# A change to a kernel

A Trainium2 kernel in raw Bass. Each change is traced through the code before it is run; then its result is given, and at the end why.

## The inputs

From the reference program:

~~~python
kernel_name = 'mk_prb_d1_jaxref_r8_b8db9f'
~~~

The reference program's inputs, by name, type and shape:

~~~text
L0_attn_x: float32 [4, 512, 256]
L0_attn_Wq: float32 [256, 256]
L0_attn_Wk: float32 [256, 16]
L0_attn_Wv: float32 [256, 16]
L0_attn_Wo: float32 [256, 256]
L0_attn_bo: float32 [256]
L0_ffn_router_w: float32 [256, 64]
L0_ffn_router_bias: float32 [64]
L0_ffn_wg: float32 [64, 256, 64]
L0_ffn_wu: float32 [64, 256, 64]
L0_ffn_wd: float32 [64, 64, 256]
L0_ffn_swg: float32 [2, 256, 256]
L0_ffn_swu: float32 [2, 256, 256]
L0_ffn_swd: float32 [2, 256, 256]
~~~

## The kernel

This version passes the check below. Parts that the changes do not touch are left out, as marked.

~~~python
import itertools
from contextlib import ExitStack
import numpy as np
import concourse.bass as bass
from concourse import mybir
B, L, D = 4, 512, 256
H, HD = 16, 16
ROT = HD // 4
WINDOW = 64
ROPE_BASE = 10000.0
MASKED = -1.0e9
E, F, TOPK = 64, 64, 4
S, HS = 2, 256
P = 128
NT = B * L // P
TPB = L // P
NC = D // P
QB = P // WINDOW
NBLK = NT * TOPK + E - 1
GS = 4
NGRP = -(-NBLK // GS)
NQK = (H + 1) * HD
NPROJ = NQK + HD + E
FC = S * HS // P
QPARTS = (0, 0, 0, 1, 1, 2)
KPARTS = (0, 1, 2, 0, 1, 0)
SROWS = len(QPARTS) * HD
MROWS = 2
QROWS = 16
EDGE = QROWS - 1
NQG = P // QROWS
NEAR = WINDOW + EDGE
KROWS = SROWS + MROWS + 2 * EDGE
GT = 4
WE = 2 * NC * F
EPS = 1e-5
LIFT = 2.0 ** 14
BEYOND, TAKEN = 3.0e38, -3.0e38
def layout_constants():
# ... lines 40 to 44 left out
    f32 = {
# ... lines 46 to 48 left out
        "ends": np.tile(P * np.arange(E), (P, 1)),
        "row": P * part[:, None],
    }
    b16 = {
# ... lines 53 to 55 left out
        "ramp": np.tile(np.arange(P), (P, 1)),
# ... lines 57 to 62 left out
    sees = np.tile(sees.reshape(2 * EDGE, 1, QROWS), (1, NQG * H, 1)).reshape(2 * EDGE, NQG * H * QROWS)
# ... lines 64 to 83 left out
SEMAPHORES = (
# ... lines 85 to 93 left out
def columns(t, widths):
    r, o = {}, 0
    for n, w in widths.items():
        r[n] = t[:, o:o + w]
        o += w
    return r
class Region:
    def __init__(self, t):
        self.t, self.o = t, 0
    def take(self, n, dt=mybir.dt.float32):
        wide = dt in (mybir.dt.float32, mybir.dt.int32, mybir.dt.uint32)
        words = n if wide else n // 2
        v = self.t[:, self.o:self.o + words]
        self.o += words
        assert self.o <= self.t.shape[1], (self.o, self.t.shape)
        return v if dt == mybir.dt.float32 else v.bitcast(dt)
def build(nc, x, Wq, Wk, Wv, Wo, bo, router_w, router_bias, wg, wu, wd, swg, swu, swd, c32, c16, edges, w32, w16, out):
    f32, bf16, f16 = mybir.dt.float32, mybir.dt.bfloat16, mybir.dt.float16
    i32, u32 = mybir.dt.int32, mybir.dt.uint32
    ALU, ACT, AX = mybir.AluOpType, mybir.ActivationFunctionType, mybir.AxisListType
    ctx = ExitStack()
    s = {n: ctx.enter_context(nc.semaphore("s_" + n)) for n in SEMAPHORES}
    def sb(name, shape, dt=f32):
        return ctx.enter_context(nc.sbuf_tensor(name, shape, dt))
    def in_steps(v, *dims):
        return bass.AP(v.tensor, v.offset, [list(v.ap[0])] + [list(d) for d in dims])
    psum = ctx.enter_context(nc.psum_tensor("bank", [P, 8 * 512], f32))
    bank = [psum[:, i * 512:(i + 1) * 512] for i in range(8)]
# ... lines 122 to 133 left out
    base_d = nc.dram_tensor("base_d", (NT, P, D), f32, kind="Internal").ap()
    xs_d = nc.dram_tensor("xs_d", (NT * P * TOPK, D), f32, kind="Internal").ap()
    y_d = nc.dram_tensor("y_d", (NBLK * P, D), f32, kind="Internal").ap()
# ... lines 137 to 151 left out
    EG = 8
    GW = EG * WE
    x_b = x.rearrange("b (t p) d -> b p t d", p=P)
    xio = Region(wall[:, 6 * GW:])
    x_in = [xio.take(TPB * D).rearrange("p (t d) -> p t d", d=D) for _ in range(B)]
# ... lines 157 to 159 left out
    VW = 2 * HD
# ... lines 161 to 171 left out
    SCORES_AT = ar.o // D
    NQ = 3
# ... lines 174 to 183 left out
    last_negmaxT = ar.take(2 * P, bf16)
    wo_sb = ar.take(NC * D).rearrange("p (c d) -> p c d", c=NC)
    rt = Region(wdn)
    logit = rt.take(NT * E).rearrange("p (t e) -> p t e", e=E)
# ... lines 188 to 199 left out
    NX, NW = 8, 4
# ... lines 201 to 205 left out
    OTHER_DOWN = NT * TOPK // GS + 1
# ... lines 207 to 213 left out
    PICKS_AT = NT - 2
    aTb = yb[1][:, 0, :].rearrange("p (c n) -> p c n", c=NC)
    ob = [yb[1][:, 1 + i, :] for i in range(2)]
    XB = NT * TOPK
    x_half = [xall[:, c * P:] for c in range(NC)]
    wall_v = wall[:, :].rearrange("p (e n) -> p e n", n=WE)
    wdn_v = wdn[:, :].rearrange("p (e d) -> p e d", d=P)
    GN = GT * P
# ... lines 222 to 224 left out
    LATE_AT = af.o // D + E - 1
    acc = af.take(NT * D).rearrange("p (t d) -> p t d", t=NT)
    ACC_AT = af.o // D + E - 1
# ... lines 228 to 230 left out
    out_t = out.rearrange("b (t p) d -> (b t) p d", p=P)
    small_bank = bank[6]
    small16 = small_bank[:, :].bitcast(bf16)
    rows = lambda w: w.rearrange("(p c) n -> p c n", c=NC)
    PER_T = QB * 2
    LOADS = {"wproj": 3 * 16, "wsh": 2 * S * 16, "wo": 4 * 16, "w": 2 * NC * 16, "wdn": 2 * 16}
    XT = lambda T: (T + 1) * PER_T
    last_fill = 1 + 2 + 2
    NHID = NT // GT * FC
    def shared_units():
        for i in range(NHID):
            yield "hidden", i
            if FC <= i < NHID - 2:
                yield "project", i - FC
        for T in range(NHID - 2 - FC, NT):
            yield "project", T
    gate_bank = lambda i: bank[(0, 1, 3)[i % 3]]
    up_bank = lambda i: bank[(4, 2, 7)[i % 3]]
    shared_bank = lambda T: bank[5 + T % 2][:, 0:D]
    FETCH_FIRST = 4
    SUM_FIRST = (10, 11, 12)
    FIRST = 10
    ROUTE = ((1, 1, 1), (1, 0, 1))
    route_at = lambda T: ROUTE[T] if T < len(ROUTE) else (0, 0, 2 - T % 2 if T < 12 else 1)
    EXPERT_ROW, EXPONENTS, BIAS_AT = 13, 4, 18
    SCATTERED_AT = lambda T: 6 if T in (NT - 4, NT - 3) else 4
    NORM = ((0,), (1,), (2, 3))
    on_act = lambda T: T % TPB >= TPB // 2
    ready = lambda T: (s["normed_act" if on_act(T) else "normed"], T // TPB * (TPB // 2) + T % (TPB // 2) + 1)
    AHEAD = (2,)
    LATE_TILES = (((3,), (), (4, 5), (6,)), ((7,), (), (), (8,))) + tuple(((), (), (t,), ()) for t in range(9, NT))
    late_tile = lambda T, i: LATE_TILES[T][i] if T < len(LATE_TILES) else ()
    proj_bank = lambda T: bank[5 if T in (4, 6) else 7]
    KVR = P
    KV_AT = 2
    kvr_of = lambda T: psum[:, KV_AT * 512 + T * KVR:KV_AT * 512 + (T + 1) * KVR]
    kvr_of_tiles = lambda lo, hi: psum[:, KV_AT * 512 + lo * KVR:KV_AT * 512 + hi * KVR].rearrange("p (t n) -> p t n", n=KVR)
    BUSY = 18
    in_group = lambda G: range(G * GS, min((G + 1) * GS, NBLK))
    up_bank_of = lambda G: bank[1 + G % 2]
    y_banks = lambda G: ((bank[3], bank[5]), (bank[6], bank[7]))[G % 2]
    turn_bank = lambda b: bank[4 * (b % 2)]
    turned = lambda b: (s["gT_dve"] if b % 2 == 0 else s["gT_out"], b // 2 + 1)
    turns_of = lambda G: [[b for b in range(4 * G + 6 + 2 * k, 4 * G + 8 + 2 * k) if b < XB] for k in range(2)]
    stack_bank = lambda T: bank[4 if T else 7]
    def tensor(pe):
        small_reader = []
        wide_reader = []
        def wide_free():
            if wide_reader:
                sem, n = wide_reader[-1]
                pe.wait_ge(sem, n)
        def small_free():
            if small_reader:
                sem, n = small_reader[-1]
                pe.wait_ge(sem, n)
        def transpose_x(T):
            b, t = divmod(T, TPB)
            if T == 0:
                pe.wait_ge(s["c32"], 16)
            sem, n = ready(T)
            pe.wait_ge(sem, n)
            if T >= 2:
                pe.wait_ge(s["xT_out"], T - 1)
            pe.transpose(bank[T % 2][:, 0:P], x_n[b][:, t, 0::NC], ident)
            pe.transpose(bank[T % 2][:, P:2 * P], x_n[b][:, t, 1::NC], ident).then_inc(s["x_T"], 1)
        def keys_and_logits(T):
            if T == 0:
                pe.wait_ge(s["router"], 16)
                pe.wait_ge(s["wproj"], LOADS["wproj"])
            pe.wait_ge(s["xT_out"], T + 1)
            for c in range(NC):
                ins = pe.matmul(kvr_of(T)[:, 0:2 * HD + E], xnT[:, c, T * P:(T + 1) * P], wproj[:, c, H * HD:],
                                start=c == 0, stop=c == NC - 1)
            ins.then_inc(s["kvr"], 1)
        def kvr_read():
            pe.wait_ge(s["biased"], 2)
            pe.wait_ge(s["logit"], 2)
            pe.wait_ge(s["kv_out"], B)
        def busy():
            pe.wait_ge(s["fill"], 1)
            for _ in range(BUSY):
                pe.matmul(bank[4][0:SROWS, 0:5 * SROWS].rearrange("p (t n) -> p t n", n=SROWS), ktok[:, 0, 0:SROWS],
                          ktok[:, 0:5, 0:SROWS], start=True, stop=True)
        def project(T):
            if T == 4:
                kvr_read()
            if proj_bank(T) is bank[7]:
                wide_free()
                wide_reader.append((s["proj_q"], T + 1))
            elif T == 6:
                pe.wait_ge(s["proj_q"], 5)
            for c in range(NC):
                ins = pe.matmul(proj_bank(T)[:, 0:H * HD], xnT[:, c, T * P:(T + 1) * P], wproj[:, c, 0:H * HD],
                                start=c == 0, stop=c == NC - 1)
            ins.then_inc(s["proj"], 1)
        def stack(T, i):
            if T == 0 and i == 0:
                pe.wait_ge(s["c16"], 16)
                pe.wait_ge(s["fill"], 1 + 2)
            if i == 0:
                pe.wait_ge(s["q_left"], 2 * T + 2)
            if T == 0 and i == 0:
                wide_free()
                wide_reader.append((s["q_out"], 2))
            if T == 1 and i == 0:
                kvr_read()
            if T or i:
                pe.wait_ge(s["q_out"], 2 * T + i)
            o = stack_bank(T)[:, :].bitcast(bf16).rearrange("p (h n) -> p h n", n=P)
            for h in range(8):
                ins = pe.transpose(o[0:SROWS + MROWS, h, :], qrow[T % 2][:, 8 * i + h, :], identb)
            ins.then_inc(s["q_T"], 1)
        def stack_k(T):
            pe.wait_ge(s["k_split"], T // TPB + 1)
            small_free()
            pe.transpose(small16[0:SROWS + MROWS, 0:P], ktok[:, T, :], identb).then_inc(s["k_T"], 1)
            small_reader.append((s["k_out"], T + 1))
        def maxima(T, w):
            if w == 0:
                pe.wait_ge(s["k_near"], T + 1)
                pe.wait_ge(s["q_out"], 2 * T + 2)
            if T == 0 and w == 0:
                pe.wait_ge(s["edges"], 3 * 16)
            for e in range(2):
                n = PER_T * T + 2 * w + e
                if n >= 2:
                    pe.wait_ge(s["max"], n - 1)
                for i in range(4):
                    u, g = 4 * w + 2 * e + i // 2, i % 2
                    at = u % 4 * QROWS + 1
                    ins = pe.matmul(bank[e][:, i * NEAR:(i + 1) * NEAR],
                                    qS[0:KROWS, T % NQ, u, 8 * g:8 * g + 8, :].rearrange("p h q -> p (h q)"),
                                    kN[0:KROWS, near_of(T), u, at:at + NEAR], start=True, stop=True)
                ins.then_inc(s["by_query"], 1)
        def place(T):
            pe.wait_ge(s["mpart"], 2 * T + 2)
            small_free()
            maxima_of = negmax[T % 2].rearrange("p m n -> p (m n)")
            if T < NT - 1:
                pe.transpose(small16[0:MROWS * H, 0:P], maxima_of, identb).then_inc(s["max_T"], 1)
            else:
                for g in range(2):
                    ins = pe.transpose(small16[0:MROWS * NQG, g * P:(g + 1) * P], maxima_of[:, g::2], identb)
                ins.then_inc(s["max_T"], 1)
            small_reader.append((s["max_out"], T + 1))
        def scores(T, w, e):
            n = PER_T * T + 2 * w + e
            if w == 0 and e == 0:
                pe.wait_ge(s[f"placed{T % 2}"], (T // 2 + 1) * MROWS * 16)
            if n == 0:
                pe.wait_ge(s["rank_read"], 2)
            if n >= 2:
                pe.wait_ge(s["exp"], n - 1)
            for i in range(2):
                u = 4 * w + 2 * e + i
                ins = pe.matmul(bank[2 + e][:, i * 256:(i + 1) * 256], kN[0:KROWS, near_of(T), u, :],
                                qS[0:KROWS, T % NQ, u, :, :].rearrange("p h q -> p (h q)"), start=True, stop=True)
            ins.then_inc(s["by_key"], 1)
        def last_scores(w):
            T = NT - 1
            for e in range(2):
                pe.wait_ge(s["exp"], PER_T * T + 2 * w + e - 1)
                for i in range(2):
                    u = 4 * w + 2 * e + i
                    pe.matmul(bank[2 + e][:, i * 256:(i + 1) * 256], kN[0:KROWS, near_of(T), u, :],
                              qS[0:KROWS, T % NQ, u, :, :].rearrange("p h q -> p (h q)"), start=i == 0, stop=False,
                              skip_group_check=True)
        def last_maxima(w):
            if w == 0:
                pe.wait_ge(s["max_out"], NT)
                pe.wait_ge(s["picks"], 16)
            for e in range(2):
                for i in range(2):
                    u = 4 * w + 2 * e + i
                    ins = pe.matmul(bank[2 + e][:, i * 256:(i + 1) * 256], picks[:, u, :], last_negmaxT[0:MROWS * NQG, :],
                                    start=False, stop=i == 1, skip_group_check=True)
                ins.then_inc(s["by_key"], 1)
        def weigh(T, w):
            n = QB * T + w
            pe.wait_ge(s["exp"], 2 * n + 2)
            if w == 1:
                v = v0[:, T, :]
            else:
                v = v1[:, T, :]
                if T % TPB == 0:
                    pe.wait_ge(s[f"v1_{T // TPB}"], 32)
                if T:
                    pe.wait_ge(s["o_out"], T)
                else:
                    pe.wait_ge(s["proj_q"], 2 * TPB - 1)
                    pe.wait_ge(s["kv_out"], B)
            by_head = probs[n % 2].rearrange("p (u h q) -> p u h q", u=4, h=H)
            for j in range(4):
                ins = pe.matmul(bank[5][32 * j:32 * j + 32, w * 256:(w + 1) * 256], v,
                                by_head[:, :, 4 * j:4 * j + 4, :].rearrange("p u h q -> p u (h q)"), start=True, stop=True)
            ins.then_inc(s["weighted"], 1)
        def tokens(T):
            pe.wait_ge(s["o_out"], T + 1)
            small_free()
            for g in range(4):
                ins = pe.transpose(small_bank[:, g * P:(g + 1) * P], oT[:, g, :], ident)
            ins.then_inc(s["o_T"], 1)
            small_reader.append((s["a_tok"], T + 1))
        def attention(T):
            pe.wait_ge(s["a_tok"], T + 1)
            for c in range(NC):
                ins = pe.transpose(small_bank[:, c * P:(c + 1) * P], a_tok[:, c * P:(c + 1) * P], ident)
            ins.then_inc(s["a_T"], 1)
            small_reader.append((s["aT"], T + 1))
        def project_out(T):
            if T == 0:
                pe.wait_ge(s["wo"], LOADS["wo"])
            pe.wait_ge(s["aT"], T + 1)
            wide_free()
            for c in range(NC):
                ins = pe.matmul(bank[7][:, 0:D], aTb[:, c, :], wo_sb[:, c, :], start=c == 0, stop=c == NC - 1)
            ins.then_inc(s["attended"], 1)
            wide_reader.append((s["with_x"], T + 1))
        def totals():
            small_free()
            for i in range(2):
                pe.wait_ge(s["member"], i + 1)
                for t in range(8):
                    ins = pe.matmul(small_bank[:, i * E:(i + 1) * E], k16["ones"], member[:, 8 * i + t, :],
                                    start=t == 0, stop=t == 7)
            ins.then_inc(s["totals"], 1)
            small_reader.append((s["totals_read"], 1))
        def rank(i):
            pe.wait_ge(s["biased"], 1)
            pe.wait_ge(s["logit"], 1)
            pe.wait_ge(s["kv_out"], 2)
            pe.wait_ge(s["member"], i + 1)
            here = member[:, 8 * i:8 * i + 8, :]
            ranks = bank[2 + i][:, :].rearrange("p (t e) -> p t e", e=E)
            pe.matmul(ranks, k16["before"], here, start=True, stop=False, skip_group_check=True)
            for t in range(7):
                pe.matmul(ranks[:, t + 1:, :], k16["ones"], member[:, 8 * i + t, :].unsqueeze(1).to_broadcast([P, 7 - t, E]),
                          start=False, stop=False, skip_group_check=True)
            pe.matmul(ranks, k16["lift"], here, start=False, stop=True, skip_group_check=True).then_inc(s["ranked"], 1)
        def expert_row():
            pe.wait_ge(s["diag"], 1)
            wide_free()
            pe.matmul(bank[7][:, 0:P], onesf, diag, start=True, stop=True).then_inc(s["expert_row"], 1)
            wide_reader.append((s["expert_read"], 1))
        def hidden(i, half):
            g, k = divmod(i, FC)
# ... lines 478 to 508 left out
        def turn(b):
            pe.wait_ge(s[f"xrow{b % NX}"], (b // NX + 1) * 16)
            if b >= 2:
                sem, n = turned(b - 2)
                pe.wait_ge(sem, n)
            elif b == 0:
                pe.wait_ge(s["max"], XT(NT - 1))
            else:
                pe.wait_ge(s["q_out"], 2 * NT)
            o = turn_bank(b)
            for c in range(NC):
                ins = pe.transpose(o[:, c * P:(c + 1) * P], xrow[b % NX][:, c::NC], ident)
            ins.then_inc(s["g_T"], 1)
        def turns(lo, hi):
            for b in range(lo, hi):
                turn(b)
        block_reg = [[ctx.enter_context(pe.register(f"block{n}_{i}")) for i in range(GS)] for n in range(2)]
        def find(G):
            if G == 0:
                pe.wait_ge(s["wslice"], 1)
            pe.load(block_reg[G % 2], wslice[0:1, 2, G * GS:(G + 1) * GS])
# ... lines 530 to 542 left out
        def ups(G):
            for i in in_group(G):
                up(i)
        def down(G):
# ... lines 547 to 549 left out
            if G == 1:
                pe.wait_ge(s["aT"], NT)
                pe.wait_ge(s["with_x"], NT)
            pe.wait_ge(s["h"], G + 1)
            pe.wait_ge(s["down_weights"], in_group(G).stop)
# ... lines 555 to 566 left out
        for T in range(NT):
# ... lines 568 to 572 left out
            if T == 12:
                stack(0, 0)
            if T == 13:
                stack_k(0)
            if T == 14:
                stack(0, 1)
        keys_and_logits(NT - 1)
        for t in AHEAD:
            project(t)
        stack_k(1)
        for T in range(NT):
            maxima(T, 0)
            for t in late_tile(T, 0):
                project(t)
            if T + 1 < NT:
                stack(T + 1, 0)
            for t in late_tile(T, 1):
                project(t)
            if T > 1:
                tokens(T - 2)
            maxima(T, 1)
            for t in late_tile(T, 2):
                project(t)
            if T == 0:
                totals()
                for i in range(2):
                    rank(i)
            if T:
                scores(T - 1, 0, 0)
                scores(T - 1, 0, 1)
            if T > 1:
                attention(T - 2)
            if T + 1 < NT:
                stack(T + 1, 1)
            if T:
                scores(T - 1, 1, 0)
                scores(T - 1, 1, 1)
            for t in late_tile(T, 3):
                project(t)
            place(T)
            if 0 < T < NT - 1:
                weigh(T - 1, 0)
                weigh(T - 1, 1)
            if T == EXPERT_ROW:
                expert_row()
            if T + 2 < NT:
                stack_k(T + 2)
            if 1 < T < NT - 1:
                project_out(T - 2)
        weigh(NT - 2, 0)
        last_scores(0)
        last_maxima(0)
        weigh(NT - 2, 1)
        project_out(NT - 3)
        turns(0, 2)
        last_scores(1)
        last_maxima(1)
        tokens(NT - 2)
        weigh(NT - 1, 0)
        turns(2, 4)
        weigh(NT - 1, 1)
        attention(NT - 2)
        turns(4, 6)
        project_out(NT - 2)
        tokens(NT - 1)
        find(0)
        up(0)
        up(1)
        turns(6, 8)
        up(2)
        up(3)
# ... lines 644 to 646 left out
        for G in range(1, NGRP + 1):
# ... lines 648 to 662 left out
            for b in turns_of(G)[1]:
                turn(b)
        pe.wait_ge(s["with_x"], NT)
        shared()
    def scalar(act):
        act.dma_start(cf[:, :], c32).then_inc(s["c32"], 16)
        act.dma_start(wproj[:, :, NQK + HD:], rows(router_w)).then_inc(s["router"], 16)
        def root(n):
            ts = slice(NORM[n][0] * TPB, (NORM[n][-1] + 1) * TPB)
            act.wait_ge(s["var"], n + 1)
            act.activation(newt[:, ts], var[:, ts], ACT.Sqrt).then_inc(s["root"], 1)
        def normalize(T):
            b, t = divmod(T, TPB)
            n = min(b, 2)
            act.wait_ge(s["scaled"], 2 * n + 2)
            act.activation(x_n[b][:, t, :], x_in[b][:, t, :], ACT.Identity, bias=newt[:, T:T + 1],
                           scale=rstd[:, T:T + 1]).then_inc(s["normed_act"], 1)
        def copy_xT(T):
            act.wait_ge(s["x_T"], T + 1)
            act.activation(xnT[:, :, T * P:(T + 1) * P], bank[T % 2][:, 0:D].rearrange("p (c n) -> p c n", c=NC),
                           ACT.Copy).then_inc(s["xT_out"], 1)
        def copy_q(T):
            act.wait_ge(s["proj"], T + 1)
            act.activation(qkv[:, T, 0:H * HD], proj_bank(T)[:, 0:H * HD], ACT.Copy, scale=0.5).then_inc(s["proj_q"], 1)
        def copy_kv(b):
            ts = slice(b * TPB, (b + 1) * TPB)
            act.wait_ge(s["kvr"], ts.stop)
            act.activation(qkv[:, ts, H * HD:NQK + HD], kvr_of_tiles(ts.start, ts.stop)[:, :, 0:2 * HD], ACT.Copy,
                           scale=0.5).then_inc(s["kv_out"], 1)
        def copy_logits(i):
            act.wait_ge(s["biased"], i + 1)
            act.activation(logit[:, 8 * i:8 * i + 8, :], kvr_of_tiles(8 * i, 8 * i + 8)[:, :, 2 * HD:2 * HD + E],
                           ACT.Copy).then_inc(s["logit"], 1)
        def cast(T, part):
            q, qt = qk[:, T, 0:H, :], qtok[T % 2]
            n, first = QPARTS.count(part), QPARTS.index(part)
            if part == 0:
                if T >= 2:
                    act.wait_ge(s["q_T"], 2 * (T - 2) + 2)
                act.wait_ge(s["roped"], T + 1)
            else:
                act.wait_ge(s["q_left"], 2 * T + 1)
            source = q if part == 0 else rest
            act.activation(qt[:, :, first:first + n, :], source.unsqueeze(2).to_broadcast([P, H, n, HD]),
                           ACT.Copy).then_inc(s["q_part"], 1)
        def stack(T, i):
            act.wait_ge(s["q_T"], 2 * T + i + 1)
            if T >= NQ and i == 0:
                act.wait_ge(s["by_key"], XT(T - NQ))
            o = stack_bank(T)[:, :].bitcast(bf16).rearrange("p (h n) -> p h n", n=P)
            act.activation(qS[0:SROWS + MROWS, T % NQ, :, 8 * i:8 * i + 8, :].rearrange("p u h q -> p h u q"),
                           o[0:SROWS + MROWS].rearrange("p h (u q) -> p h u q", u=NQG), ACT.Copy).then_inc(s["q_out"], 1)
        def scores(T, w, e):
            n = QB * T + w
            if n >= 2 and e == 0:
                act.wait_ge(s["weighted"], n - 1)
            act.wait_ge(s["by_key"], 2 * n + e + 1)
            act.activation(probs[n % 2][:, e * 512:(e + 1) * 512], bank[2 + e][:, :], ACT.Exp).then_inc(s["exp"], 1)
        def attention(T):
            act.wait_ge(s["a_T"], T + 1)
            if T:
                act.wait_ge(s["attended"], T)
            act.activation(aTb, small_bank[:, 0:D].rearrange("p (c n) -> p c n", c=NC), ACT.Copy).then_inc(s["aT"], 1)
        def exponents():
            act.wait_ge(s["shifted"], 1)
            act.activation(expo, expo, ACT.Exp).then_inc(s["expo"], 1)
        def shared():
            for i in range(NHID):
                act.wait_ge(s["shared"], i + 1)
                if i >= 2:
                    act.wait_ge(s["ah"], i - 1)
                act.activation(th[i % 2], gate_bank(i), ACT.Tanh, scale=0.5).then_inc(s["th"], 1)
        def turn(b):
            if b == 1:
                act.wait_ge(s["q_left"], 2 * NT)
                act.wait_ge(s["weighted"], QB * (NT - 2))
            elif b == FIRST + 1:
                act.wait_ge(s["k_T"], NT)
                act.wait_ge(s["q_T"], 2 * NT)
                act.wait_ge(s["proj"], NT)
                act.wait_ge(s["weighted"], QB * NT)
            elif b in (SCORES_AT, SCORES_AT + 1):
                act.wait_ge(s["by_key"], XT(NT - 1))
                act.wait_ge(s["a_T"], NT)
                act.wait_ge(s["attended"], NT)
            act.wait_ge(s["g_T"], b + 1)
            act.activation(xall[:, b * D:(b + 1) * D], turn_bank(b)[:, 0:D], ACT.Copy).then_inc(s["gT_out"], 1)
        def silu(G):
            n = len(in_group(G)) * P
            act.wait_ge(s["up"], in_group(G).stop)
            if G:
                act.wait_ge(s["h"], G)
            act.activation(sg[0:F, 0:n], up_bank_of(G)[0:F, 0:n], ACT.Silu).then_inc(s["silu"], 1)
        def copy_y(G):
            n = len(in_group(G))
            act.wait_ge(s["down"], 2 * (G + 1))
            if G == 1:
                act.wait_ge(s["base_stored0"], NT // 2 * 16)
                act.wait_ge(s["base_stored1"], NT // 2 * 16)
            if G >= 2:
                act.wait_ge(s[f"y{G % 2}"], G // 2 * 16)
            for half, o in enumerate(y_banks(G)[0:2 if G < NGRP - 2 else 1]):
                act.activation(yb[G % 2][:, 0:n, half * P:(half + 1) * P], o[:, 0:n * P].rearrange("p (j d) -> p j d", d=P),
                               ACT.Copy).then_inc(s["y_out"], 1)
# ... lines 767 to 771 left out
        for T in range(NT):
# ... lines 773 to 794 left out
            if T == 13:
                stack(0, 0)
            if T == 14:
                cast(1, 1)
            if T == 15:
                stack(0, 1)
        copy_kv(B - 1)
        copy_logits(0)
        copy_q(AHEAD[0])
        copy_logits(1)
        for T in range(NT):
            for t in late_tile(T, 0):
                copy_q(t)
            if T + 2 < NT:
                cast(T + 2, 0)
            if T + 1 < NT:
                stack(T + 1, 0)
            for t in late_tile(T, 1):
                copy_q(t)
            if T + 2 < NT:
                cast(T + 2, 1)
            for t in late_tile(T, 2):
                copy_q(t)
            if T:
                scores(T - 1, 0, 0)
            if T > 1:
                attention(T - 2)
            if T:
                scores(T - 1, 0, 1)
                scores(T - 1, 1, 0)
                scores(T - 1, 1, 1)
            for t in late_tile(T, 3):
                copy_q(t)
            if T + 1 < NT:
                stack(T + 1, 1)
            if T == 0:
                act.wait_ge(s["c32"], 16)
                act.activation(unread[:, :], ident[:, 0:1], ACT.Exp)
            if T == EXPONENTS:
                exponents()
        scores(NT - 1, 0, 0)
        scores(NT - 1, 0, 1)
        turn(1)
        scores(NT - 1, 1, 0)
        scores(NT - 1, 1, 1)
        turn(3)
        attention(NT - 2)
        turn(5)
        act.activation(unread[:, :], ident[:, 0:1], ACT.Silu)
        turn(7)
        silu(0)
        attention(NT - 1)
        turn(9)
# ... lines 848 to 861 left out
    def vector(dve):
        rs_n = [0]
        def rs(ins):
            rs_n[0] += 1
            ins.then_inc(s["rs"], 1)
            dve.wait_ge(s["rs"], rs_n[0])
        def statistics(b, tiles):
            dve.wait_ge(s[f"x{b}"], 16)
            for t in tiles:
                dve.bn_stats(stats[:, b % 2 * TPB + t, :], x_in[b][:, t, :]).then_inc(s["stats"], 1)
        def moments(b):
            for t in range(TPB):
                dve.wait_ge(s["stats"], b * TPB + t + 1)
                dve.bn_aggr(mv[:, b * TPB + t, :], stats[:, b % 2 * TPB + t, :]).then_inc(s["moments"], 1)
        def variance(n):
            ts = slice(NORM[n][0] * TPB, (NORM[n][-1] + 1) * TPB)
            dve.wait_ge(s["moments"], ts.stop)
            dve.tensor_scalar(var[:, ts], mv[:, ts, 1], EPS, None, ALU.add).then_inc(s["var"], 1)
        def scale(n):
            ts = slice(NORM[n][0] * TPB, (NORM[n][-1] + 1) * TPB)
            dve.wait_ge(s["root"], n + 1)
            rs(dve.reciprocal(rstd[:, ts], newt[:, ts]))
            rs(dve.tensor_tensor(newt[:, ts], rstd[:, ts], rstd[:, ts], ALU.mult))
            rs(dve.tensor_tensor(newt[:, ts], newt[:, ts], var[:, ts], ALU.mult))
            rs(dve.tensor_scalar(newt[:, ts], newt[:, ts], -0.5, 1.5, ALU.mult, ALU.add))
            dve.tensor_tensor(rstd[:, ts], rstd[:, ts], newt[:, ts], ALU.mult).then_inc(s["scaled"], 1)
            dve.wait_ge(s["scaled"], 2 * n + 1)
            dve.scalar_tensor_tensor(newt[:, ts], mv[:, ts, 0], -1.0, rstd[:, ts], ALU.mult, ALU.mult).then_inc(s["scaled"], 1)
        def normalize(b, n):
            dve.wait_ge(s["scaled"], 2 * n + 1)
            for t in range(TPB // 2):
                T = b * TPB + t
                dve.tensor_scalar(x_n[b][:, t, :], x_in[b][:, t, :], mv[:, T, 0:1], rstd[:, T:T + 1],
                                  ALU.subtract, ALU.mult).then_inc(s["normed"], 1)
        def stack(T):
            dve.wait_ge(s["k_T"], T + 1)
            if T == 0:
                dve.wait_ge(s["fill"], last_fill)
            else:
                dve.wait_ge(s["k_near"], T)
            dve.tensor_copy(kS[0:SROWS + MROWS, T % 2, WINDOW:], small16[0:SROWS + MROWS, 0:P])
            dve.tensor_copy(kS[0:SROWS + MROWS, (T + 1) % 2, 0:WINDOW],
                            small16[0:SROWS + MROWS, P - WINDOW:P]).then_inc(s["k_out"], 1)
        def near(T):
            there = [t for t in range(T) if near_of(t) == near_of(T)]
            if there:
                dve.wait_ge(s["by_key"], XT(there[-1]))
            dve.wait_ge(s["k_out"], T + 1)
            to, of = kN[0:SROWS + MROWS, near_of(T)], kS[0:SROWS + MROWS, T % 2, :]
            n = WINDOW // QROWS
            dve.tensor_copy(in_steps(to, (n * P, QB), (P + QROWS, n), (1, NEAR + 1)),
                            in_steps(of, (WINDOW, QB), (QROWS, n), (1, NEAR + 1))).then_inc(s["k_near"], 1)
        def leave(T, part):
            q, qt = qk[:, T, 0:H, :], qtok[T % 2]
            dve.wait_ge(s["q_part"], 2 * T + part + 1)
            if part:
                dve.wait_ge(s["q_left"], 2 * T + 1)
            dve.tensor_tensor(qt[:, :, QPARTS.index(2), :] if part else rest, rest if part else q,
                              qt[:, :, QPARTS.index(part), :], ALU.subtract).then_inc(s["q_left"], 1)
        def maxima(T, w):
            for e in range(2):
                dve.wait_ge(s["by_query"], PER_T * T + 2 * w + e + 1)
                dve.tensor_reduce(maxf[T % 2][:, w * 8 + 4 * e:w * 8 + 4 * e + 4],
                                  bank[e][:, 0:4 * NEAR].rearrange("p (g n) -> p g n", g=4), AX.X, ALU.max,
                                  negate=True).then_inc(s["max"], 1)
        def split(T):
            m, f = negmax[T % 2], maxf[T % 2]
            dve.wait_ge(s["max"], XT(T))
            if T >= 2:
                dve.wait_ge(s["max_T"], T - 1)
            dve.tensor_copy(m[:, 0, :], f).then_inc(s["mpart"], 1)
            dve.wait_ge(s["mpart"], 2 * T + 1)
            dve.tensor_tensor(m[:, 1, :], f, m[:, 0, :], ALU.subtract).then_inc(s["mpart"], 1)
        def place(T):
            dve.wait_ge(s["max_T"], T + 1)
            if T >= 2:
                dve.wait_ge(s[f"placed{T % 2}"], T // 2 * MROWS * 16)
            if T < NT - 1:
                dve.tensor_copy(negmaxT[T % 2][0:MROWS * H, :], small16[0:MROWS * H, 0:P]).then_inc(s["max_out"], 1)
            else:
                dve.tensor_copy(last_negmaxT[0:MROWS * NQG, :], small16[0:MROWS * NQG, 0:2 * P]).then_inc(s["max_out"], 1)
        def output(T):
            dve.wait_ge(s["weighted"], QB * T + 2)
            if T:
                dve.wait_ge(s["o_T"], T)
            dve.tensor_copy(oT.rearrange("p g (a q) -> p a g q", q=QROWS),
                            bank[5][:, :].rearrange("p (a g q) -> p a g q", g=4, q=QROWS)).then_inc(s["o_out"], 1)
        def tokens(T):
            o = small_bank[:, :].rearrange("p (j c) -> p j c", c=2 * HD)
            dve.wait_ge(s["o_T"], T + 1)
            if T:
                dve.wait_ge(s["a_T"], T)
            dve.reciprocal(rden.unsqueeze(2), o[:, :, HD:HD + 1]).then_inc(s["rden"], 1)
            dve.wait_ge(s["rden"], T + 1)
            dve.tensor_tensor(a_tok.rearrange("p (j c) -> p j c", c=HD), o[:, :, 0:HD],
                              rden.unsqueeze(2).to_broadcast([P, H, HD]), ALU.mult).then_inc(s["a_tok"], 1)
        def add_x(T):
            b, t = divmod(T, TPB)
            dve.wait_ge(s["attended"], T + 1)
            if T >= 2:
                dve.wait_ge(s[f"base_stored{T % 2}"], T // 2 * 16)
            dve.tensor_tensor(ob[T % 2], bank[7][:, 0:D], x_in[b][:, t, :], ALU.add).then_inc(s["with_x"], 1)
        def turn(b):
            if b == 0:
                dve.wait_ge(s["q_part"], 2 * NT)
                dve.wait_ge(s["k_T"], NT)
                dve.wait_ge(s["weighted"], QB * (NT - 2))
            elif b == FIRST:
                dve.wait_ge(s["q_T"], 2 * NT)
                dve.wait_ge(s["proj"], NT)
                dve.wait_ge(s["weighted"], QB * NT)
            elif b in (SCORES_AT, SCORES_AT + 1):
                dve.wait_ge(s["by_key"], XT(NT - 1))
                dve.wait_ge(s["a_T"], NT)
                dve.wait_ge(s["attended"], NT)
            dve.wait_ge(s["g_T"], b + 1)
            dve.tensor_copy(xall[:, b * D:(b + 1) * D], turn_bank(b)[:, 0:D]).then_inc(s["gT_dve"], 1)
        route_n = [0]
        def chain(ins):
            route_n[0] += 1
            ins.then_inc(s["route"], 1)
            dve.wait_ge(s["route"], route_n[0])
        over_k = lambda v: v.unsqueeze(2).to_broadcast([P, NT, TOPK])
        def routing():
            dve.wait_ge(s["bias"], 16)
            dve.wait_ge(s["c32"], 16)
            dve.wait_ge(s["c16"], 16)
            chain(dve.memset(biased[:, :, E:], BEYOND))
            for i in range(2):
# ... lines 991 to 993 left out
                dve.tensor_tensor(biased[:, ts, 0:E], kvr_of_tiles(ts.start, ts.stop)[:, :, 2 * HD:2 * HD + E],
                                  bias_sb[:, :].unsqueeze(1).to_broadcast([P, 8, E]), ALU.add).then_inc(s["biased"], 1)
                dve.wait_ge(s["biased"], i + 1)
                for t in range(8 * i, 8 * i + 8):
# ... lines 998 to 1010 left out
            dve.memset(cmp, 1.0)
            chain(dve.tensor_tensor(total, starts[:, 0, :], starts[:, 1, :], ALU.add))
            chain(dve.tensor_tensor_scan(ends, cmp, total, 0.0, ALU.mult, ALU.add))
            chain(dve.tensor_tensor(total, ends, total, ALU.subtract))
            chain(dve.tensor_tensor(starts[:, 1, :], starts[:, 0, :], total, ALU.add))
            chain(dve.tensor_copy(starts[:, 0, :], total))
            yield
            for i in range(2):
                ts = slice(8 * i, 8 * i + 8)
                dve.wait_ge(s["ranked"], i + 1)
                dve.tensor_tensor(lifted[:, ts, :], bank[2 + i][:, :].rearrange("p (t e) -> p t e", e=E),
                                  starts[:, i, :].unsqueeze(1).to_broadcast([P, 8, E]), ALU.add).then_inc(s["rank_read"], 1)
                dve.wait_ge(s["rank_read"], i + 1)
                for t in range(8 * i, 8 * i + 8):
                    ins = dve.max(pos8[:, t, :], lifted[:, t, :])
                chain(ins)
                dve.tensor_scalar(slot_i[:, ts, :], pos8[:, ts, 0:TOPK], -LIFT, None, ALU.add).then_inc(s["slots"], 1)
                yield
            chain(dve.scalar_tensor_tensor(ends, ends, 1.0, k32["ends"], ALU.max, ALU.add))
            chain(dve.tensor_scalar(cmp, ends, k32["row"], None, ALU.is_le))
            chain(dve.tensor_reduce(blk_expert, cmp, AX.X, ALU.add))
            chain(dve.tensor_scalar(blk_expert, blk_expert, float(E - 1), None, ALU.min))
            chain(dve.tensor_scalar(diag, ident, blk_expert, None, ALU.mult))
# ... lines 1034 to 1048 left out
            dve.scalar_tensor_tensor(y_row[:, :, :], expert, float(P), pos8[:, :, 0:TOPK], ALU.mult,
                                     ALU.add).then_inc(s["rows"], 1)
            yield
            dve.wait_ge(s["expo"], 1)
# ... lines 1053 to 1080 left out
            dve.wait_ge(s["diag"], 1)
            dve.tensor_copy(erow, bank[7][:, 0:P]).then_inc(s["expert_read"], 1)
            dve.wait_ge(s["expert_read"], 1)
            chain(dve.tensor_scalar(wslice[0:1, 0, :], erow[0:1, :], float(WE), None, ALU.mult))
# ... lines 1085 to 1089 left out
        def hidden(G):
            n = len(in_group(G)) * P
            dve.wait_ge(s["silu"], G + 1)
            if G >= 2:
                dve.wait_ge(s["down"], 2 * (G - 1))
            for half in (slice(0, F), slice(F, P)):
                ins = dve.tensor_tensor(hT[G % 2][half, 0:n], up_bank_of(G)[F:P, 0:n], sg[0:F, 0:n], ALU.mult)
            ins.then_inc(s["h"], 1)
        def copy_last_y(G):
            n = len(in_group(G))
            dve.wait_ge(s["down"], 2 * (G + 1))
            dve.wait_ge(s[f"y{G % 2}"], G // 2 * 16)
            dve.tensor_copy(yb[G % 2][:, 0:n, P:2 * P], y_banks(G)[1][:, 0:n * P].rearrange("p (j d) -> p j d", d=P)).then_inc(s["y_out_dve"], 1)
        def shared_hidden(i):
            g, k = divmod(i, FC)
            dve.wait_ge(s["th"], i + 1)
            if i >= 2:
                dve.wait_ge(s["hs"], i - 1)
            dve.scalar_tensor_tensor(ah[i % 2], th[i % 2], 1.0, gate_bank(i), ALU.add, ALU.mult).then_inc(s["ah"], 1)
            dve.wait_ge(s["ah"], i + 1)
            if k == 0 and g >= 2:
                dve.wait_ge(s["projected"], (g - 1) * GT)
            dve.scalar_tensor_tensor(hs[g % 2][:, k, :], ah[i % 2], 0.5, up_bank(i), ALU.mult, ALU.mult).then_inc(s["hs"], 1)
        def add_bias(b):
            dve.wait_ge(s["bo"], 16)
            dve.wait_ge(s[f"acc{b}"], 16)
            a = acc[:, b * TPB:(b + 1) * TPB, :]
            dve.tensor_tensor(a, a, bo_late.unsqueeze(1).to_broadcast([P, TPB, D]), ALU.add).then_inc(s["with_bo"], 1)
        def add_shared(T):
            dve.wait_ge(s["with_bo"], T // TPB + 1)
            if T in SUM_FIRST:
                dve.wait_ge(s["sum"], TOPK * (T + 1))
            dve.wait_ge(s["projected"], T + 1)
            dve.tensor_tensor(acc[:, T, :], acc[:, T, :], shared_bank(T), ALU.add).then_inc(s["based"], 1)
        def sum_up(T):
            a = acc[:, T, :]
# ... lines 1126 to 1131 left out
            for k in range(TOPK):
# ... lines 1133 to 1136 left out
                dve.scalar_tensor_tensor(a, yk[:, T, k, :], gate[:, T, k:k + 1], a, ALU.mult,
                                         ALU.add).then_inc(s["sum"], 1)
        every = range(TPB)
        statistics(0, every)
# ... lines 1141 to 1152 left out
        moments(2)
        statistics(3, every)
        moments(3)
        variance(2)
        scale(2)
        normalize(2, 2)
        normalize(3, 2)
        leave(0, 0)
        leave(0, 1)
        route = routing()
        next(route)
        leave(1, 0)
        next(route)
        stack(0)
        near(0)
        leave(1, 1)
        next(route)
        for T in range(NT):
            steps = route_at(T)
            if T + 1 < NT:
                stack(T + 1)
            maxima(T, 0)
            if T + 2 < NT:
                leave(T + 2, 0)
            if T > 2:
                add_x(T - 3)
            if T > 1:
                tokens(T - 2)
            for _ in range(steps[0]):
                next(route, None)
            maxima(T, 1)
            split(T)
            for _ in range(steps[1]):
                next(route, None)
            if T + 2 < NT:
                leave(T + 2, 1)
            place(T)
            for _ in range(steps[2]):
                next(route, None)
            if T + 1 < NT:
                near(T + 1)
            if T:
                output(T - 1)
        turn(0)
        add_x(NT - 3)
        tokens(NT - 2)
        turn(2)
        output(NT - 1)
        turn(4)
        add_x(NT - 2)
        tokens(NT - 1)
        turn(6)
        hidden(0)
        turn(8)
        for G in range(1, NGRP + 1):
            if G == 1:
                add_x(NT - 1)
            for b in turns_of(G)[0][:1]:
                turn(b)
            if G == NGRP - 1:
                copy_last_y(G - 1)
            if G < NGRP:
# ... lines 1215 to 1239 left out
    def gpsimd(pool):
# ... lines 1241 to 1251 left out
        def prep(ins):
            prep_n[0] += 1
            ins.then_inc(s["prep"], 1)
            pool.wait_ge(s["prep"], prep_n[0])
        def prepare_k(b):
# ... lines 1257 to 1266 left out
            pool.tensor_tensor(x1, krope[0], krope[1], ALU.subtract)
            prep(pool.tensor_tensor(x2, krope[2], krope[3], ALU.add))
            parts = ktok[:, ts, 0:SROWS].rearrange("p t (i d) -> p t i d", d=HD)
            twice = lambda v: v.unsqueeze(2).to_broadcast([P, TPB, 2, HD])
# ... lines 1271 to 1276 left out
        def rotate(T):
# ... lines 1278 to 1289 left out
            yield
            pool.tensor_tensor(x12[:, :, 1], rope[0][:, :, 1], rope[1][:, :, 0], ALU.add).then_inc(s["roped"], 1)
            yield
        def scatter():
            pool.wait_ge(s["normed"], NT // 2)
            pool.wait_ge(s["normed_act"], NT // 2)
            for T in range(NT):
                b, t = divmod(T, TPB)
                pool.wait_ge(s["slots"], T // (NT // 2) + 1)
                for k in range(TOPK):
                    pool.indirect_dma_start(out=xs_d, out_offset=bass.IndirectOffsetOnAxis(ap=slot_i[:, T, k:k + 1], axis=0),
                                            in_=x_n[b][:, t, :], in_offset=None).then_inc(s["scattered"], 16)
                    yield
        expert_reg, down_reg = [[[ctx.enter_context(pool.register(f"{what}{n}_{i}")) for i in range(GS)] for n in range(2)]
                                for what in ("expert", "down")]
        def find_expert(G):
            pool.load(expert_reg[G % 2], wslice[0:1, 0, G * GS:(G + 1) * GS])
        def find_down(G):
            pool.load(down_reg[G % 2], wslice[0:1, 1, G * GS:(G + 1) * GS])
# ... lines 1309 to 1341 left out
        def rotate_whole(T):
            for _ in rotate(T):
                pass
# ... lines 1345 to 1353 left out
        for T in range(NT):
# ... lines 1355 to 1377 left out
        def fetch(T, k, of):
            pool.indirect_dma_start(out=yk[:, T, k, :], out_offset=None, in_=of,
                                    in_offset=bass.IndirectOffsetOnAxis(ap=y_row[:, T, k:k + 1], axis=0)
                                    ).then_inc(s[f"fetched{T}" if T < NT - 1 else f"last_fetched{k}"], 16)
        pool.wait_ge(s["y0"], NGRP // 2 * 16)
        for T in range(FETCH_FIRST):
            fetch(T, TOPK - 1, y_d[0:(NGRP - 1) * GS * P])
        pool.wait_ge(s["y1"], NGRP // 2 * 16)
        for T in range(NT):
# ... lines 1387 to 1390 left out
    def sync(sp):
        def load_x(b):
            sp.dma_start(x_in[b], x_b[b]).then_inc(s[f"x{b}"], 16)
        def load_experts(groups):
            for i in groups:
                for half in range(2):
                    es = slice(i * EG + half * EG // 2, i * EG + (half + 1) * EG // 2)
                    for g, w in enumerate((wg, wu)):
                        sp.dma_start(wall_v[:, es, g * NC * F:(g + 1) * NC * F],
                                     w[es].rearrange("e (p c) f -> p e (c f)", c=NC)).then_inc(s[f"w{i}"], 16)
                        yield
# ... lines 1402 to 1420 left out
        for g in range(4):
            r = g % 2 * 4 * HD
            sp.dma_start(wo_sb[r:r + 4 * HD, g // 2, :], heads[g]).then_inc(s["wo"], 16)
        for _ in load_experts(range(2)):
            pass
        sp.wait_ge(s["v_fill"], 3)
        def load_v1(b):
            ts = slice(b * TPB, (b + 1) * TPB)
            sp.wait_ge(s["kv_out"], b + 1)
            sp.dma_start(v1[WINDOW:P, ts, 0:HD], v0[0:WINDOW, ts, 0:HD]).then_inc(s[f"v1_{b}"], 16)
            sp.dma_start(v1[0:WINDOW, b * TPB + 1:(b + 1) * TPB, 0:HD],
                         v0[WINDOW:P, b * TPB:(b + 1) * TPB - 1, 0:HD]).then_inc(s[f"v1_{b}"], 16)
        def load_down(groups):
            for j in groups:
                es = slice(j * EG, (j + 1) * EG)
                if j == E // EG - 2:
                    sp.wait_ge(s["by_key"], XT(NT - 1))
                for h in range(2):
                    sp.dma_start(wdn_v[h * F:(h + 1) * F, es],
                                 wd[es, :, h * P:(h + 1) * P].rearrange("e f d -> f e d")).then_inc(s[f"wdn{j}"], 16)
                    yield
        def place(T):
            sp.wait_ge(s["max_out"], T + 1)
            if T >= NQ:
                sp.wait_ge(s["by_key"], XT(T - NQ))
            for i in range(MROWS):
                dst = qS[SROWS + i:SROWS + i + 1, T % NQ, :, :, :].rearrange("o u (g h) q -> o (u g) (h q)", g=2)
                sp.dma_start(dst, negmaxT[T % 2][i * H:(i + 1) * H, :]).then_inc(s[f"placed{T % 2}"], 16)
        def store_base(T):
            sp.wait_ge(s["with_x"], T + 1)
            sp.dma_start(base_d[T], ob[T % 2]).then_inc(s[f"base_stored{T % 2}"], 16)
        def load_block(b):
            if b == 0:
                sp.wait_ge(s["scattered"], NT * TOPK * 16)
                sp.wait_ge(s["gate"], 1)
            if b == NX // 2:
                sp.wait_ge(s["wslice"], 1)
            if b >= NX:
                sp.wait_ge(s["g_T"], b - NX + 1)
            sp.dma_start(xrow[b % NX], xs_d[b * P:(b + 1) * P, :]).then_inc(s[f"xrow{b % NX}"], 16)
        def load_blocks(lo, hi):
            for b in range(lo, hi):
                load_block(b)
# ... lines 1464 to 1468 left out
        DOWN_AT, NEXT_DOWN_AT = 7, 12
        for T in range(NT):
            if T == NT - 1:
                load_blocks(0, NX)
                sp.wait_ge(s["with_x"], 3 * TPB)
                last_group = load_experts((EG - 1,))
                next(last_group)
# ... lines 1476 to 1509 left out
        def store_y(G):
            n = len(in_group(G))
            if G < NGRP - 2:
                sp.wait_ge(s["y_out"], 2 * (G + 1))
            else:
                sp.wait_ge(s["y_out"], 2 * (NGRP - 2) + G - (NGRP - 2) + 1)
                sp.wait_ge(s["y_out_dve"], G - (NGRP - 2) + 1)
            sp.dma_start(y_d[G * GS * P:(G * GS + n) * P, :].rearrange("(j p) d -> p j d", p=P),
                         yb[G % 2][:, 0:n, :]).then_inc(s[f"y{G % 2}"], 16)
        def load_late():
            sp.wait_ge(s["up"], LATE_AT)
            for g, w in enumerate((swg, swu)):
                for n in range(S):
                    sp.dma_start(wsh[:, :, g, n, :], rows(w[n])).then_inc(s["wsh"], 16)
                    yield
            sp.dma_start(wshd, swd.rearrange("s (k p) d -> p (s k) d", p=P)).then_inc(s["wshd"], 16)
            yield
        def load_base():
            sp.wait_ge(s["up"], ACC_AT)
            for b in range(B):
                ts = slice(b * TPB, (b + 1) * TPB)
                sp.dma_start(acc[:, ts, :], base_d[ts].rearrange("t p d -> p t d")).then_inc(s[f"acc{b}"], 16)
                yield
# ... lines 1533 to 1553 left out
        for T in range(NT):
# ... lines 1555 to 1564 left out
_INS = ["x", "Wq", "Wk", "Wv", "Wo", "bo", "router_w", "router_bias", "wg", "wu", "wd", "swg", "swu", "swd"]
def kernel(**inputs):
# ... lines 1567 to 1573 left out
    args = [nc.dram_tensor(n, a.shape, mybir.dt.from_np(a.dtype), kind="ExternalInput").ap() for n, a in arrays.items()]
    out = nc.dram_tensor("out_0", (B, L, D), mybir.dt.float32, kind="ExternalOutput").ap()
# ... lines 1576 to 1579 left out
~~~

## The check

Each version is built for the chip and then run in the instruction-level simulator with its race detector on. The run must end, and the outputs must be finite and agree with the reference within bounds. A version can fail by a data race, a semaphore race, a deadlock, NaN or inf, wrong values, a read of memory that it has not written, or a refusal by the build. The simulator fills memory that was never written with NaN and refuses most reads of bytes that still belong to an earlier tile. The race detector takes semaphore waits and drains, with what follows from them, as order. Queue order serves between TensorE's matmuls and transposes, except in the row-tile case below; on another engine it does not order a compute instruction's write after an earlier compute instruction's read, whatever the distance. It also counts as data races, when nothing orders them, two engines on one PSUM bank and 32-partition quadrant, reads included; two matmuls from different row tiles of one tiling mode into one bank and quadrant; and two Pool instructions in which different Q7 cores both read or both write the same 16 partitions, the cores being counted from each operand's start partition. A wait on an engine's compute instruction covers its earlier compute instructions. Most reads of SBUF or PSUM bytes last written under another tensor's name are refused, padding included.

## Change 1, to the kernel above

~~~diff
--- before.py
+++ after.py
@@ -261,6 +261,7 @@
     LATE_TILES = (((3,), (), (4, 5), (6,)), ((7,), (), (), (8,))) + tuple(((), (), (t,), ()) for t in range(9, NT))
     late_tile = lambda T, i: LATE_TILES[T][i] if T < len(LATE_TILES) else ()
     proj_bank = lambda T: bank[5 if T in (4, 6) else 7]
+    out_bank = bank[7][:, D:2 * D]
     KVR = P
     KV_AT = 2
     kvr_of = lambda T: psum[:, KV_AT * 512 + T * KVR:KV_AT * 512 + (T + 1) * KVR]
@@ -442,11 +443,11 @@
             if T == 0:
                 pe.wait_ge(s["wo"], LOADS["wo"])
             pe.wait_ge(s["aT"], T + 1)
-            wide_free()
+            if T:
+                pe.wait_ge(s["with_x"], T)
             for c in range(NC):
-                ins = pe.matmul(bank[7][:, 0:D], aTb[:, c, :], wo_sb[:, c, :], start=c == 0, stop=c == NC - 1)
+                ins = pe.matmul(out_bank, aTb[:, c, :], wo_sb[:, c, :], start=c == 0, stop=c == NC - 1)
             ins.then_inc(s["attended"], 1)
-            wide_reader.append((s["with_x"], T + 1))
         def totals():
             small_free()
             for i in range(2):
@@ -600,10 +601,10 @@
             if T:
                 scores(T - 1, 0, 0)
                 scores(T - 1, 0, 1)
+            if T + 1 < NT:
+                stack(T + 1, 1)
             if T > 1:
                 attention(T - 2)
-            if T + 1 < NT:
-                stack(T + 1, 1)
             if T:
                 scores(T - 1, 1, 0)
                 scores(T - 1, 1, 1)
@@ -612,11 +613,12 @@
             place(T)
             if 0 < T < NT - 1:
                 weigh(T - 1, 0)
+            if T + 2 < NT:
+                stack_k(T + 2)
+            if 0 < T < NT - 1:
                 weigh(T - 1, 1)
             if T == EXPERT_ROW:
                 expert_row()
-            if T + 2 < NT:
-                stack_k(T + 2)
             if 1 < T < NT - 1:
                 project_out(T - 2)
         weigh(NT - 2, 0)
@@ -817,10 +819,10 @@
                 copy_q(t)
             if T:
                 scores(T - 1, 0, 0)
+                scores(T - 1, 0, 1)
             if T > 1:
                 attention(T - 2)
             if T:
-                scores(T - 1, 0, 1)
                 scores(T - 1, 1, 0)
                 scores(T - 1, 1, 1)
             for t in late_tile(T, 3):
@@ -960,7 +962,7 @@
             dve.wait_ge(s["attended"], T + 1)
             if T >= 2:
                 dve.wait_ge(s[f"base_stored{T % 2}"], T // 2 * 16)
-            dve.tensor_tensor(ob[T % 2], bank[7][:, 0:D], x_in[b][:, t, :], ALU.add).then_inc(s["with_x"], 1)
+            dve.tensor_tensor(ob[T % 2], out_bank, x_in[b][:, t, :], ALU.add).then_inc(s["with_x"], 1)
         def turn(b):
             if b == 0:
                 dve.wait_ge(s["q_part"], 2 * NT)
@@ -1174,8 +1176,6 @@
             maxima(T, 0)
             if T + 2 < NT:
                 leave(T + 2, 0)
-            if T > 2:
-                add_x(T - 3)
             if T > 1:
                 tokens(T - 2)
             for _ in range(steps[0]):
@@ -1187,6 +1187,8 @@
             if T + 2 < NT:
                 leave(T + 2, 1)
             place(T)
+            if T > 2:
+                add_x(T - 3)
             for _ in range(steps[2]):
                 next(route, None)
             if T + 1 < NT:
~~~

### Trace

1. Hunks in order.
- New name `out_bank = bank[7][:, D:2 * D]`, columns 256 to 511 of bank 7.
- TensorE `project_out`: `wide_free()` and the `wide_reader` entry `(with_x, T + 1)` go; `wait_ge(with_x, T)` comes for T ≥ 1; the matmuls write `out_bank`.
- TensorE loop: `stack(T + 1, 1)` (bank 4) moves before `attention(T - 2)` (bank 6).
- TensorE loop: `stack_k(T + 2)` (bank 6) moves between `weigh(T - 1, 0)` and `weigh(T - 1, 1)`.
- ScalarE loop: `scores(T - 1, 0, 1)` moves before `attention(T - 2)`.
- VectorE `add_x` reads `out_bank`.
- VectorE loop: `add_x(T - 3)` moves from before `tokens(T - 2)` to after `place(T)`.

2. Users of bank 7 in the loop. `project(t)` writes `bank[7][:, 0:H * HD]`, columns 0 to 255, for t other than 4 and 6, and ScalarE `copy_q(t)` reads them. `expert_row` writes columns 0 to 127 at T = 13. `project_out` writes and `add_x` reads columns 256 to 511. All span 128 partitions, so all four quadrants. The Trainium skill, page "PSUM — Partial Sum Buffer", states that two engines on one bank and quadrant collide even at disjoint columns, reads against reads included. The check counts this as a data race.

3. Schedule. `LATE_TILES[T]` for T = 2 to 8 is `((), (), (T + 7,), ())`, so trip T runs `project(T + 7)` in slot 2, after `maxima(T, 1)`. `project_out(T - 2)` closes trips 2 to 14. `add_x(T - 3)` runs in VectorE trips 3 to 15. Trips 3 to 8 therefore hold both `project(T + 7)` and `add_x(T - 3)`. Before the change, `project(10)` waited through `wide_free()` on `(with_x, 1)`, appended by `project_out(0)`.

4. Is `add_x(0)` ordered against TensorE `project(10)` in trip 3? `wide_free()` now finds `(proj_q, 10)` from `project(9)`, which says nothing of `with_x`. The reverse order needs a test. `add_x(0)` follows VectorE `place(3)`, which waits `max_T ≥ 4`. That increment sits on the transpose in TensorE `place(3)`, issued after `project(10)`. A wait on an engine's compute instruction covers its earlier compute instructions, so the write of `project(10)` precedes the read. The next `project` write, `project(11)` in trip 4, follows `project_out(1)`, which waits `with_x ≥ 1`. Both sides close.

5. Is `project_out(1)` ordered after ScalarE `copy_q(10)`, now that `wide_free()` is gone? It waits `aT ≥ 2`, from ScalarE `attention(1)`. In ScalarE trip 3, `copy_q(10)` in slot 2 comes before `attention(1)`, so the wait covers it. `copy_q(8)` in slot 3 of trip 1 is covered by `aT ≥ 1` from trip 2 in the same way.

6. Is VectorE `add_x(0)` ordered against ScalarE `copy_q(10)`? Both read bank 7.
- Order copy then add: `add_x(0)` waits `attended ≥ 1` (TensorE trip 2, which knows ScalarE `attention(0)`) and inherits `max_T ≥ 4`. The latest ScalarE knowledge in TensorE `place(3)` comes from its trip-3 waits.
- `stack(4, 1)` waits `q_out ≥ 9`, which is ScalarE `stack(4, 0)`, issued before `copy_q(10)`.
- `scores(2, 0, e)` have n = 8, 9 and wait `exp ≥ 7, 8`, from ScalarE trip 2.
- `scores(2, 1, 0)` has n = 4·2 + 2 = 10 and waits `exp ≥ 9`. The ninth `exp` increment is ScalarE `scores(2, 0, 0)`, in trip 3, directly after `for t in late_tile(T, 2): copy_q(t)`.
- So `copy_q(10)` precedes `exp ≥ 9`, which precedes TensorE `place(3)`, `max_T ≥ 4` and `add_x(0)`. Trip 8 runs alike: n = 30 waits `exp ≥ 29`, `scores(7, 0, 0)` after `copy_q(15)`. `copy_q(11)` waits `proj ≥ 12`, behind `with_x ≥ 1`. The pair is ordered both ways.

7. `expert_row` in trip 13. `wide_free()` gives `(proj_q, 16)`. Before the change the entry was `(with_x, 11)` from `project_out(10)`. `add_x(10)` runs in VectorE trip 13 after `place(13)`. TensorE runs `place(13)`, `weigh(12, 0)`, `stack_k(15)`, `weigh(12, 1)`, `expert_row()`. Does any wait there follow `add_x(10)`?
- `weigh(12, 0)` waits `o_out ≥ 12`, `output(11)` of VectorE trip 12.
- `stack_k(15)` calls `small_free()`, last entry `(max_out, 14)`: VectorE `place(13)`, the instruction before `add_x(10)`.
- `exp ≥ 52` rests on `by_key` from before TensorE `place(13)`.
- On TensorE `with_x ≥ 11` is waited only by `project_out(11)`, after `expert_row`.
- `diag ≥ 1` remains. Its increment lies in left-out lines of `routing`. `route_at(13)` is `(0, 0, 1)`, so the one routing step of trip 13 comes after `add_x(10)`. The printed `diag` product stands in the section after the second `slots` yield. Three steps precede the loop, trip 0 adds three, trip 1 two, and trips 2 to 11 add 15, so 23 steps are done by trip 12. The `gate`, `rows` and `wslice` work follows `diag`; which step carries the increment is not printed. Only an increment in trip 13 or later would order the pair.

8. The reverse hazard: VectorE's `erow` copy of bank 7 waits `diag ≥ 1` and a left-out line; `project_out(11)` formerly waited `(expert_read, 1)` through `wide_free()`. It now waits `aT ≥ 12` and `with_x ≥ 11`. `add_x(10)` precedes the trip-13 routing step, and the copy must follow `expert_row`. In the passing code the copy cannot come later than that step, since `project_out(11)` waited on it while VectorE trip 14 needs TensorE trip 14. It cannot come earlier, since `expert_row` follows `max_out ≥ 13` only in trip 13. So the `erow` read runs after `add_x(10)`, and `project_out(11)` writes bank 7 with no wait on `expert_read`. The pair is unordered.

9. Remaining moves. `stack(T + 1, 1)` waits `q_out ≥ 2T + 3` from ScalarE `stack(T + 1, 0)`, no cycle. `stack_k` keeps `small_free()`. ScalarE `scores(T - 1, 0, 1)` needs only `by_key`, issued earlier.

10. Trips 2 to 12 close. In trip 13 bank 7 is left unguarded: `expert_row` against `add_x(10)` unless `diag` orders it, and `project_out(11)` against the `erow` read regardless. A bank conflict is expected to be reported there.

Verdict before the run: it fails with a data race (chance of passing: 6 in 100).

### Result

The version failed with a data race.

~~~text
PsumBankConflict: PSUM bank conflict (core 0): PE WRITE(bank) and the earlier DVE READ(bank) both use PSUM bank 7, partitions 0-31, and nothing orders them: the earlier instruction is DVE instruction #418 and engine PE is only synchronized with DVE instructions through #417.
Prior Instruction I-6487 : DVE TensorTensor wait:S[s_base_stored0]>=80 out=[dt.float32@spare_set+4992:[[5760, 128], [1, 256]]] in=[dt.float32@bank_set+3840:[[4096, 128], [1, 256]], dt.float32@wall_set+14848:[[16384, 128], [1, 256]]] op=AluOpType.add  update:S[s_with_x]++1
Current Instruction I-1858 :  PE Matmult wait:S[s_proj_q]>=16 out=[dt.float32@bank_set+3584:[[4096, 128], [1, 128]]] in=[dt.float32@small_set+737:[[1152, 128], [1, 128]], dt.float32@small_set+865:[[1152, 128], [1, 128]]] start_tensor_calc=True stop_tensor_calc=True tile_size=(128, 128) tile_position=(0, 0)  update:S[s_expert_row]++1
~~~

## Trying a fix

Step 7 found this pair. The DVE TensorTensor, waiting `s_base_stored0` ≥ 80, is `add_x(10)`, #418; the PE Matmult, waiting `s_proj_q` ≥ 16, is `expert_row`. The removed reader entry needs an explicit `with_x` wait. Step 8's pair needs an `expert_read` wait.

~~~diff
--- before.py
+++ after.py
@@ -446,4 +446,6 @@
             if T:
                 pe.wait_ge(s["with_x"], T)
+            if T == EXPERT_ROW - 2:
+                pe.wait_ge(s["expert_read"], 1)
             for c in range(NC):
                 ins = pe.matmul(out_bank, aTb[:, c, :], wo_sb[:, c, :], start=c == 0, stop=c == NC - 1)
@@ -472,4 +474,5 @@
         def expert_row():
             pe.wait_ge(s["diag"], 1)
+            pe.wait_ge(s["with_x"], EXPERT_ROW - 2)
             wide_free()
             pe.matmul(bank[7][:, 0:P], onesf, diag, start=True, stop=True).then_inc(s["expert_row"], 1)
~~~

`with_x` ≥ 11 puts `add_x(10)` before `expert_row`; `add_x(10)` needs only TensorE `place(13)` and earlier work, so no cycle is seen. `expert_read` ≥ 1 restores the old wait before `project_out(11)`, its copy following `add_x(10)` in the same VectorE trip. The risk is a second bank 7 or bank 6 pair hidden in left-out lines. The other moves keep their printed guards, so passing is likely. Chance of passing: 86 in 100.

The patched version passed the check.

The run confirms that the patched version passes; it was not run on a chip. The patch cures the fault: both waits order real accesses to bank 7. They give up the overlap of `expert_row` with `add_x(10)` and of `project_out(11)` with the `erow` copy. The second wait was not tested alone, and the place of the `erow` copy rests on left-out lines. `add_x(10)` also waits `base_stored0` ≥ 80 from the sync queue. Moving `add_x(T - 3)` back before `place(T)` would cover the first pair through the `max_out` ≥ 14 wait of `stack_k(15)`, but it would take away the `max_T` wait on which step 4 rests, and leave `add_x(0)` unordered against `project(10)`.

## Why change 1 failed

The rule comes from the message and agrees with the Trainium skill, page "PSUM — Partial Sum Buffer": two engines must be ordered per bank and quadrant, even at disjoint columns. Before the change, the `wide_reader` entry of `project_out(10)` protected these lines.

A chip would be harmed whenever the two accesses overlap: that page reports a collision error and wrong read data (not run).

The trace in hindsight. Step 7 decided it and named the reported pair. Its doubt over `diag` rested on left-out lines of `routing`. The message settles it: TensorE was not synchronized with `add_x(10)`, so `diag` does not order the pair.

Step 8 is false at "`expert_row` follows `max_out ≥ 13` only in trip 13". That wait belongs to `stack_k(14)` in trip 12; trip 13 waits `max_out ≥ 14`. Its conclusion stands through `mpart ≥ 28` in TensorE `place(13)`, but also rests on a left-out wait before the `erow` copy. Its fault was never reported by a run, since the patched version orders that pair too. The failing run reported no bank conflict in trips 2 to 12 and the patched version passed, as steps 4 to 6 held.

To carry over. When a PSUM result moves to other columns of the same bank and leaves a shared reader list such as `wide_reader`, list every writer and reader of that bank in the same 32-partition quadrants, one-off users like `expert_row` included, and find the wait that orders each pair of accesses by different engines. Disjoint columns do not replace that wait.
